# A change to a kernel

A Trainium2 kernel in raw Bass. Each change is traced through the code before it is run; then its result is given, and at the end why.

## The inputs

From the reference program:

~~~python
kernel_name = 'mk_decoder_postln_d1_seqx_r4_9ea57d'
~~~

The reference program's inputs, by name, type and shape:

~~~text
x: float32 [8, 256, 512]
ctx_2048: float32 [8, 256, 512]
mask_BxS2_ik0: int32 [8, 256]
L0_attn_W_Q: float32 [16, 512, 128]
L0_attn_W_K: float32 [16, 512, 128]
L0_attn_W_V: float32 [16, 512, 128]
L0_attn_W_O: float32 [16, 128, 512]
L0_attn_b_Q: float32 [16, 128]
L0_attn_b_K: float32 [16, 128]
L0_attn_b_V: float32 [16, 128]
L0_attn_b_O: float32 [512]
L0_xattn_Wq: float32 [512, 512]
L0_xattn_bq: float32 [512]
L0_xattn_Wk: float32 [512, 512]
L0_xattn_bk: float32 [512]
L0_xattn_Wv: float32 [512, 512]
L0_xattn_bv: float32 [512]
L0_xattn_Wo: float32 [512, 512]
L0_xattn_bo: float32 [512]
L0_xattn_ln_gamma: float32 [512]
L0_xattn_ln_beta: float32 [512]
L0_xattn_residual_scale: float32 []
L0_ffn_w1: float32 [2048, 512]
L0_ffn_b1: float32 [2048]
L0_ffn_gamma: float32 [2048]
L0_ffn_beta: float32 [2048]
L0_ffn_w2: float32 [512, 2048]
L0_ffn_b2: float32 [512]
~~~

## The kernel

This version passes the check below. Parts that the changes do not touch are left out, as marked.

~~~python
import itertools
from contextlib import ExitStack
import concourse.bass as bass
from concourse import mybir
F32 = mybir.dt.float32
F32R = mybir.dt.float32r
BF16 = mybir.dt.bfloat16
F16 = mybir.dt.float16
U8 = mybir.dt.uint8
I32 = mybir.dt.int32
ALU = mybir.AluOpType
ACT = mybir.ActivationFunctionType
AX_X = mybir.AxisListType.X
P = 128
def decoder_layer(nc, T, out):
    B, S, D = T["x"].shape
    HEADS = T["w_self"].shape[0] * 2
    GROUPS = HEADS // 2
    TILES = B * S // P
# ... lines 20 to 28 left out
    F = T["gamma1"].shape[0]
    W_PIECES, W_COLS = T["w_ffn"].shape[0], T["w_ffn"].shape[2]
    FCH = F // P
# ... lines 32 to 34 left out
    with ctx:
# ... lines 36 to 39 left out
        acc = keep("acc", [P, TILES, D])
# ... lines 41 to 49 left out
        psum = ctx.enter_context(nc.psum_tensor("psum", [P, 8 * 512], F32))
        bank = [psum[:, i * 512:(i + 1) * 512] for i in range(8)]
# ... lines 52 to 103 left out
def self_attention(nc, T, env, keep):
# ... lines 105 to 107 left out
    (F, recips, bias_rows, W_PIECES, W_COLS, w_part, w_sum, w_mean, w_inv, ones, rnd, nrnd, w_signs, ROUND) = (
        env[n] for n in ("F recips bias_rows W_PIECES W_COLS w_part w_sum w_mean w_inv ones rnd nrnd w_signs "
                         "ROUND").split())
# ... lines 111 to 119 left out
    psQ, psK, psV, psO, psS0, psS1, psT, psZ = bank
    psS = (psS0, psS1)
    with ExitStack() as ctx:
        def sem(name):
            return keep.enter_context(nc.semaphore(name))
# ... lines 125 to 201 left out
        def live(t, lag):
            return not isinstance(t, int) or 0 <= t - lag < UNITS
# ... lines 204 to 228 left out
        def sync(sp):
# ... lines 230 to 253 left out
            for w in range(PAIRS):
                sp.wait_ge(x_split, (w + 1) * CH)
                sp.dma_start(acc[:, w * CH:(w + 1) * CH, :], x_rows[:, w * CH:(w + 1) * CH, :]).then_inc(acc_in, 16)
# ... lines 257 to 302 left out
        def tensor(pe):
            def three(ps, pairs, chunk_ready=None):
                last = None
                for n, (ah, al, bh, bl) in enumerate(pairs):
# ... lines 307 to 310 left out
                    last = pe.matmul(ps, al, bh, start=False, stop=n == len(pairs) - 1)
# ... lines 312 to 327 left out
            def project_v(t, k):
# ... lines 329 to 332 left out
                for j in range(2):
# ... lines 334 to 336 left out
                    last = three(psV[:, j * 256:(j + 1) * 256],
                                 [(x_hi[:, c, tok], x_lo[:, c, tok], wv[c][0], wv[c][1]) for c in range(CH)])
                last.then_inc(v_proj, 1)
# ... lines 340 to 348 left out
            def turn(u, b):
# ... lines 350 to 353 left out
                for n in range(3):
                    last = pe.transpose(psT[:, n * P:(n + 1) * P], p[:, b, n * P:(n + 1) * P], ident[:])
                last.then_inc(turned, 1)
            def mix(u, k, b):
# ... lines 358 to 365 left out
                last = pe.matmul(psZ[:, o + P:o + S], v[:, w % 2, 2 * b + 1, h * P:(h + 1) * P],
                                 pT[:, b, S:LW], start=False, stop=True)
                if b == 1:
                    last.then_inc(z_mm, 1)
# ... lines 370 to 456 left out
        def vector(dve):
# ... lines 458 to 487 left out
            def scale_weights():
                dve.wait_ge(w_meant, 1)
                nc.vector.tensor_scalar(w_mean[:], psT[:, LW:LW + 2], 1.0 / (W_PIECES // 2 * W_COLS * P), W_EPS,
                                        ALU.mult, ALU.max).then_inc(w_meaned, 1)
                dve.wait_ge(w_meaned, 1)
                nc.vector.reciprocal(w_inv[:], w_mean[:]).then_inc(w_inverted, 1)
            def mask_and_max(u, b):
# ... lines 495 to 498 left out
                nc.vector.scalar_tensor_tensor(s[:, b, :], psS[b][:, 0:LW], SELF_SCALE, tri[:],
                                               ALU.mult, ALU.mult).then_inc(s_ready, 1)
# ... lines 501 to 506 left out
            def rope(t, k, which, g2):
                ps = (psQ, psK)[which]
                dve.wait_ge(qk_proj, t * 2 + which + 1)
                wait(dve, qk_ready, (t - 1) * 2 + which + 1)
                bias = qk_bias[:, which, g2]
                for o, i, tab, dst in ((slice(0, P), slice(0, P), cos, rope_a),
# ... lines 513 to 515 left out
                    last = nc.vector.scalar_tensor_tensor(
# ... lines 517 to 519 left out
                last.then_inc(qk_turned, 1)
            def times_sign(u, b):
                dve.wait_ge(e_ready, u * 2 + b + 1)
                wait(dve, turned, (u - 1) * 2 + b + 1)
                nc.vector.tensor_tensor(p[:, b, :], e[:, b, :], sgn[:, b, :], ALU.mult).then_inc(p_ready, 1)
# ... lines 525 to 546 left out
            def add_output(t, k, j):
# ... lines 548 to 553 left out
                nc.vector.tensor_tensor(tile, o_bank(n + j)[:, :], tile, ALU.add).then_inc(o_added, 1)
# ... lines 555 to 617 left out
        def scalar(act):
            def round_x(w):
                if w > 0:
                    act.wait_ge(xT_in[w], 16)
                for c in range(CH):
                    if w == 0:
                        act.wait_ge(chunk_in[c], 16)
                    nc.scalar.copy(x_hi[:, c, w * W:(w + 1) * W], acc[:, w * CH + c, :]).then_inc(x_rounded, 1)
# ... lines 626 to 660 left out
            def sign_piece(q):
# ... lines 662 to 667 left out
                nc.scalar.activation(raw, raw, ACT.Identity, scale=w_inv[:, of:of + 1], bias=rnd[:]
# ... lines 669 to 671 left out
                nc.scalar.activation(w_sign[:], raw, ACT.Sign, bias=nrnd[:]).then_inc(w_signed, 1)
            def ffn_pieces(t, k, i):
# ... lines 674 to 676 left out
                elif i < SCALED_IN:
                    if k in (6, 1, 2, 3):
                        total_piece(i * 4 + (6, 1, 2, 3).index(k))
                elif i == SCALED_IN:
                    if k in (2, 3):
                        sign_piece(k - 2)
                elif k in (5, 6, 1, 2, 3, 4):
# ... lines 684 to 747 left out
        def gpsimd(pool):
# ... lines 749 to 752 left out
            def split_x(w):
                tok = slice(w * W, (w + 1) * W)
                for c in range(CH):
                    pool.wait_ge(x_rounded, w * CH + c + 1)
                    nc.gpsimd.tensor_tensor(x_lo[:, c, tok], acc[:, w * CH + c, :], x_hi[:, c, tok].bitcast(F32),
                                            ALU.subtract).then_inc(x_split, 1)
            def add_rope(t, k, which):
                pool.wait_ge(qk_turned, t * 2 + which + 1)
                wait(pool, scores, (t - 2) * 2 + 2)
                nc.gpsimd.tensor_tensor(qk[:, k % 2, which, :], rope_a[:, which, :], rope_b[:, which, :],
                                        ALU.add).then_inc(qk_ready, 1)
            def norm(u, b):
                pool.wait_ge(inv_ready, u * 2 + b + 1)
                for rows, cols in ((0, slice(0, P)), (1, slice(P, LW))):
                    n = cols.stop - cols.start
                    last = nc.gpsimd.tensor_tensor(p[:, b, cols], p[:, b, cols],
                                                   inv[:, b, rows:rows + 1].broadcast_to([P, n]), ALU.mult)
                last.then_inc(p_normed, 1)
# ... lines 771 to 780 left out
            def emit(t, k, i):
# ... lines 782 to 796 left out
                elif live(t, 0):
# ... lines 798 to 820 left out
def cross_attention(nc, T, env, keep):
    (acc, ident, bank, psum, o_added, x2_ready, B, CH, D, S, TILES, CROSS_SCALE, LN_EPS, UNITS) = (env[n] for n in (
        "acc ident bank psum o_added x2_ready B CH D S TILES CROSS_SCALE LN_EPS UNITS").split())
# ... lines 824 to 827 left out
    H = P // HEADS_IN
# ... lines 829 to 831 left out
    psS, psA, psP, psO = bank[0:4], bank[4], (bank[5], bank[6]), bank[7]
    LIMIT = 50.0
    v_proj, qk_proj, w_split, s_ready, qk_turned, v_ready, pT_ready, attend_mm = (
        env["shared_sems"][n] for n in "v_proj qk_proj w_split s_ready qk_turned v_ready pT_ready attend_mm".split())
# ... lines 836 to 839 left out
    with ExitStack() as ctx:
        def sem(name):
            return keep.enter_context(nc.semaphore(name))
# ... lines 843 to 850 left out
        x1 = sb("x1", [P, 2, D])
# ... lines 852 to 855 left out
        b_o = sb("b_o", [P, D])
        vb = sb("vb", [P, D])
        ob = sb("ob", [P, D])
        small = sb("xsmall", [P, 32])
        q_bias, k_bias, mask_i, rs_raw = (small[:, lo:hi] for lo, hi in ((0, 4), (4, 8), (8, 24), (24, 25)))
# ... lines 861 to 864 left out
        v = sb("xv", [P, 2, 2, D])
        y = sb("y", [P, 2, 2, D])
# ... lines 867 to 871 left out
        gamma = sb("gamma", [P, D])
        beta = sb("beta", [P, D])
# ... lines 874 to 886 left out
        shift = sb("shift", [P, 3, 2])
# ... lines 888 to 947 left out
        def live(b, back=0):
            return not isinstance(b, int) or 0 <= b - back < B
# ... lines 950 to 976 left out
        def tensor(pe):
            def three(ps, pairs):
                for n, (ah, al, bh, bl) in enumerate(pairs):
                    pe.matmul(ps, ah, bh, start=n == 0, stop=False)
                    pe.matmul(ps, ah, bl, start=False, stop=False)
                    last = pe.matmul(ps, al, bh, start=False, stop=n == len(pairs) - 1)
                return last
            def feature_chunk(ps, first, o, src_hi, src_lo):
                return three(ps[:, 0:S], [(w_hi[:, first + o, c * P:(c + 1) * P], w_lo[:, first + o, c * P:(c + 1) * P],
# ... lines 986 to 996 left out
            def project_k(b, o):
# ... lines 998 to 1001 left out
                elif o == 1:
                    wait(pe, kq_out, b * 8)
                elif o == 2:
# ... lines 1005 to 1007 left out
                ps = psP[(0, 1, 1, 0)[o]]
                feature_chunk(ps, K_, o, c_hi, c_lo).then_inc(kq_mm, 1)
            def project_v(b, j):
# ... lines 1011 to 1019 left out
                tok = slice(j * P, (j + 1) * P)
                three(psP[j][:, :], [(c_hi[:, c, tok], c_lo[:, c, tok], w_hi[:, V_ + c, :], w_lo[:, V_ + c, :])
                                     for c in range(CH)]).then_inc(v_mm, 1)
            def turn_x(b, j):
# ... lines 1024 to 1029 left out
                elif j == 0:
# ... lines 1031 to 1033 left out
                for c in range(CH):
                    last = pe.transpose(turned_x(b, j)[:, c * P:(c + 1) * P],
                                        first_x1(b, j)[:, c * P:(c + 1) * P], ident[:])
                last.then_inc(t_mm, 1)
            def project_q(b, o):
# ... lines 1039 to 1047 left out
                elif o >= 2:
                    pe.wait_ge(kq_out, b * 8 + 4 + (o - 1))
                feature_chunk(psP[o % 2], Q_, o, x_hi, x_lo).then_inc(kq_mm, 1)
            PARTS = ((lambda b: (project_k(b, 0), project_k(b, 1), project_v(b, 0))),
# ... lines 1052 to 1054 left out
            def score(b, par, c):
# ... lines 1056 to 1059 left out
                for kt in range(2):
                    for h in range(HEADS_IN):
                        rows = slice(h * H, (h + 1) * H)
                        last = pe.matmul(psS[h][:, kt * S:(kt + 1) * S], kT[rows, par, c, kt * P:(kt + 1) * P],
                                         qT[rows, par, c, :], start=True, stop=True)
                last.then_inc(s_mm, 1)
            def mix(b, par, c):
# ... lines 1067 to 1075 left out
                for kt in range(HALVES):
                    for h in range(HEADS_IN):
                        last = pe.matmul(psA[h * H:(h + 1) * H, S:2 * S], ones[:],
                                         e[:, c % 2, h, kt * S:(kt + 1) * S], start=kt == 0, stop=kt == 1,
                                         tile_position=(0, h * H))
                last.then_inc(av_mm, 1)
            def output(b, par, j):
# ... lines 1083 to 1091 left out
                tok = slice(j * P, (j + 1) * P)
                three((psP[1] if final else psO)[:, :], [(o_hi[:, par, c, tok], o_lo[:, par, c, tok], w_hi[:, O_ + c, :], w_lo[:, O_ + c, :])
                                  for c in range(CH)]).then_inc(o_mm, 1)
            def emit(b, par):
                for i in range(CH):
# ... lines 1097 to 1113 left out
                    elif i in (1, 2) and live(b, 1):
# ... lines 1115 to 1125 left out
        def first_x1(b, j):
            return acc[:, tile_at(b, j), :] if isinstance(b, int) and b == 0 else x1[:, j, :]
        def vector(dve):
# ... lines 1129 to 1132 left out
            def set_consts():
# ... lines 1134 to 1138 left out
                nc.vector.tensor_scalar(mask[:, :, 1], mask[:, :, 0], -1.0, LIMIT, ALU.add, ALU.mult
                                        ).then_inc(consts, 1)
                nc.vector.tensor_tensor(rs2[:], rs[:], rs[:], ALU.mult).then_inc(consts, 1)
                nc.vector.tensor_scalar(q_bias_s[:], q_bias[:], CROSS_SCALE, None, ALU.mult).then_inc(consts, 1)
                nc.vector.tensor_scalar(less_rs[:], rs[:], -1.0, None, ALU.mult).then_inc(consts, 1)
# ... lines 1144 to 1150 left out
            def norm(b, c):
# ... lines 1152 to 1157 left out
                nc.vector.scalar_tensor_tensor(o32[:, c % 2, :], psA[:, 0:S], 1.0 / (1.0 + 1e-8), inv[:],
                                               ALU.mult, ALU.mult).then_inc(normed, 1)
            def take_v(b, par, j):
                dve.wait_ge(v_mm, b * 2 + j + 1)
                nc.vector.tensor_tensor(v[:, par, j, :], psP[j][:, :], vb[:], ALU.add).then_inc(v_out, 1)
            def take_x(b, j):
                dve.wait_ge(t_rounded, b * 2 + j + 1)
                tok = slice(j * P, (j + 1) * P)
                nc.vector.tensor_tensor(x_lo[:, :, tok], turned_x(b, j)[:, :].rearrange("p (c t) -> p c t", c=CH),
                                        x_hi[:, :, tok].bitcast(F32), ALU.subtract).then_inc(t_out, 1)
            def statistics(n, b, j, src, first_free, done=None):
# ... lines 1169 to 1171 left out
                nc.vector.bn_stats(stats[:, n, j, :], src).then_inc(stat_done[n], 1)
                dve.wait_ge(stat_done[n], i + 1)
                nc.vector.memset(carrier[:], 0.0)
                nc.vector.bn_aggr(mv[:, n, j, :], stats[:, n, j, :]).then_inc(aggr_done[n], 1)
            def guard_variance(n, b):
                dve.wait_ge(aggr_done[n], b * 2 + 2)
                wait(dve, rooted[n], b)
                if n == 1:
                    nc.vector.tensor_scalar(guard[:, n, :], mv[:, n, :, 1], rs2[:], LN_EPS, ALU.mult, ALU.add
                                            ).then_inc(guarded[n], 1)
                else:
                    nc.vector.tensor_scalar(guard[:, n, :], mv[:, n, :, 1], LN_EPS, None, ALU.add
                                            ).then_inc(guarded[n], 1)
            def x1_statistics(b):
                for j in range(2):
                    dve.wait_ge(biased, b * 2 + j + 1)
                    statistics(0, b, j, acc[:, tile_at(b, j), :], (x1_ready, b * 2))
                guard_variance(0, b)
            def take_y(b, par, j):
                dve.wait_ge(o_mm, b * 2 + j + 1)
                wait(dve, summed, b * 2 - 2)
                ps = psP[1] if isinstance(b, int) and (b, j) == (B - 1, 1) else psO
                nc.vector.tensor_tensor(y[:, par, j, :], ps[:, :], ob[:], ALU.add).then_inc(y_out, 1)
# ... lines 1195 to 1198 left out
            def finish_last():
                tile, res = y[:, LPAR, 1, :], acc[:, TILES - 1, :]
                dve.wait_ge(z_done, TILES)
                nc.vector.tensor_tensor(tile, tile, gamma[:], ALU.mult).then_inc(last_step, 1)
                dve.wait_ge(last_step, 1)
                nc.vector.tensor_tensor(tile, tile, beta[:], ALU.add).then_inc(last_step, 1)
                dve.wait_ge(last_step, 2)
                nc.vector.tensor_tensor(res, res, tile, ALU.add).then_inc(last_step, 1)
# ... lines 1207 to 1209 left out
                statistics(2, B - 1, 0, acc[:, TILES - 2, :], (x2_ready, (B - 1) * 2), TILES - 1)
                guard_variance(2, B - 1)
            def sum_statistics(b):
                for j in range(2):
                    dve.wait_ge(summed, b * 2 + j + 1)
                    statistics(2, b, j, acc[:, tile_at(b, j), :], (x2_ready, b * 2))
                guard_variance(2, b)
            def x2_norm(b):
                dve.wait_ge(rooted[2], b + 1)
                for j in range(2):
                    nc.vector.tensor_scalar(acc[:, tile_at(b, j), :], acc[:, tile_at(b, j), :], mv[:, 2, j, 0:1],
                                            rstd[:, 2, j:j + 1], ALU.subtract, ALU.mult).then_inc(x2_ready, 1)
            def x2_max(b):
                for j in range(2):
                    dve.wait_ge(x2_ready, b * 2 + j + 1)
                    nc.vector.tensor_reduce(xmax[:, bass.ds(b * 2 + j, 1)], acc[:, tile_at(b, j), :], AX_X, ALU.max,
# ... lines 1226 to 1281 left out
        def scalar(act):
# ... lines 1283 to 1291 left out
            def take_k(b, par, o):
# ... lines 1293 to 1295 left out
                ps = (psP[0], psA)[o % 2] if b == 0 else psP[(0, 1, 1, 0)[o]]
                nc.scalar.activation(kT[:, par, o, :], ps[:, 0:S], ACT.Identity,
                                     bias=k_bias[:, o:o + 1]).then_inc(kq_out, 1)
            def take_q(b, par, o):
# ... lines 1300 to 1302 left out
                nc.scalar.activation(qT[:, par, o, :], psP[o % 2][:, 0:S], ACT.Identity, scale=CROSS_SCALE,
                                     bias=q_bias_s[:, o:o + 1]).then_inc(kq_out, 1)
            def round_x(b, j):
                act.wait_ge(t_mm, b * 2 + j + 1)
                tok = slice(j * P, (j + 1) * P)
                nc.scalar.copy(x_hi[:, :, tok], turned_x(b, j)[:, :].rearrange("p (c t) -> p c t", c=CH)
                               ).then_inc(t_rounded, 1)
            def keep_x(b, j):
                act.wait_ge(x1_ready, b * 2 + j + 1)
                nc.scalar.copy(acc[:, tile_at(b, j), :], x1[:, j, :])
            def x1_norm(b):
                act.wait_ge(rooted[0], b + 1)
                nc.scalar.activation(less[:, 0, :], rstd[:, 0, :], ACT.Identity, scale=-1.0).then_inc(x1_shifted, 1)
                act.wait_ge(x1_shifted, b * 3 + 1)
                for j in range(2):
                    nc.scalar.activation(shift[:, 0, j:j + 1], mv[:, 0, j, 0:1], ACT.Identity, scale=less[:, 0, j:j + 1]
                                         ).then_inc(x1_shifted, 1)
                act.wait_ge(x1_shifted, b * 3 + 3)
                for j in range(2):
                    nc.scalar.activation(first_x1(b, j), acc[:, tile_at(b, j), :], ACT.Identity, scale=rstd[:, 0, j:j + 1],
                                         bias=shift[:, 0, j:j + 1]).then_inc(x1_ready, 1)
            def scale_y(b, par):
                act.wait_ge(rooted[1], b + 1)
                nc.scalar.activation(rstd_s[:], rstd[:, 1, :], ACT.Identity, scale=rs[:]).then_inc(scaled, 1)
                nc.scalar.activation(less[:, 1, :], rstd[:, 1, :], ACT.Identity, scale=less_rs[:]).then_inc(scaled, 1)
                act.wait_ge(scaled, b * 2 + 2)
                for j in range(2):
                    nc.scalar.activation(shift[:, 1, j:j + 1], mv[:, 1, j, 0:1], ACT.Identity, scale=less[:, 1, j:j + 1]
                                         ).then_inc(z_shifted, 1)
                act.wait_ge(z_shifted, b * 2 + 2)
                for j in range(2):
                    nc.scalar.activation(y[:, par, j, :], y[:, par, j, :], ACT.Identity, scale=rstd_s[:, j:j + 1],
                                         bias=shift[:, 1, j:j + 1]).then_inc(z_done, 1)
            def late_norm(b):
                n = b - (B - 3)
                act.wait_ge(rooted[2], b + 1)
                nc.scalar.activation(less[:, 2, :], rstd[:, 2, :], ACT.Identity, scale=-1.0).then_inc(x2_shifted, 1)
                act.wait_ge(x2_shifted, n * 3 + 1)
                for j in range(2):
                    nc.scalar.activation(shift[:, 2, j:j + 1], mv[:, 2, j, 0:1], ACT.Identity, scale=less[:, 2, j:j + 1]
                                         ).then_inc(x2_shifted, 1)
                act.wait_ge(x2_shifted, n * 3 + 3)
                for j in range(2):
                    tile = acc[:, tile_at(b, j), :]
                    nc.scalar.activation(tile, tile, ACT.Identity, scale=rstd[:, 2, j:j + 1],
                                         bias=shift[:, 2, j:j + 1]).then_inc(x2_ready, 1)
            def exps(b, par, c, kt):
# ... lines 1350 to 1353 left out
                nc.scalar.activation(part, part, ACT.Exp, scale=mask_now[:, par, kt, 0:1],
                                     bias=mask_now[:, par, kt, 1:2]).then_inc(e_ready, 1)
# ... lines 1356 to 1358 left out
            def emit(b, par):
                for i in range(CH):
# ... lines 1361 to 1383 left out
                    if live(nb):
# ... lines 1385 to 1388 left out
                        elif i == 2:
# ... lines 1390 to 1393 left out
                        elif i == 3:
# ... lines 1395 to 1406 left out
        def gpsimd(pool):
# ... lines 1408 to 1420 left out
            def add_bias(b):
                for j in range(2):
                    tile = acc[:, tile_at(b, j), :]
                    nc.gpsimd.tensor_tensor(tile, tile, b_o[:], ALU.add).then_inc(biased, 1)
# ... lines 1425 to 1428 left out
            def finish_y(b, par):
                for j in range(1 if isinstance(b, int) and b == B - 1 else 2):
# ... lines 1431 to 1434 left out
                    nc.gpsimd.tensor_tensor(tile, tile, gamma[:], ALU.mult).then_inc(gammaed, 1)
                    pool.wait_ge(gammaed, b * 2 + j + 1)
                    nc.gpsimd.tensor_tensor(tile, tile, beta[:], ALU.add).then_inc(betaed, 1)
                    pool.wait_ge(betaed, b * 2 + j + 1)
                    nc.gpsimd.tensor_tensor(acc[:, tile_at(b, j), :], acc[:, tile_at(b, j), :], tile, ALU.add
# ... lines 1440 to 1469 left out
            passage.update(split_context=lambda: split_c(0), add_bias=first_bias, root=lambda: root(0, 0, (x1_ready, 0)),
                           split_lows=lambda lo, hi: [split_low(n) for n in LOWS[lo:hi]])
# ... lines 1472 to 1476 left out
def feed_forward(nc, T, out, env, keep):
    (acc, ident, bank, psum, x2_ready, out_done, B, CH, D, F, FCH, TILES, LN_EPS, ROUND, ones, w_part, w_sum, w_mean,
     w_inv, rnd, nrnd, w_signs, xmax, recips, bias_rows) = (env[n] for n in (
         "acc ident bank psum x2_ready out_done B CH D F FCH TILES LN_EPS ROUND ones w_part w_sum w_mean w_inv rnd "
         "nrnd w_signs xmax recips bias_rows").split())
    QMAX = 127.0
    EPS = 1e-5
    psH, psO, psR = bank[0:4], (bank[7], bank[6]), bank[5]
# ... lines 1485 to 1490 stand in the diff
        def sb(name, shape, dt=F32):
            return ctx.enter_context(nc.sbuf_tensor(name, shape, dt))
        w1 = sb("w1", [P, CH, F], BF16)
        gamma = sb("gamma1", [P, F])
        hT = sb("hT", [P, 2, FCH, P], F16)
        w2 = sb("w2", [P, FCH, D], BF16)
        beta = sb("beta1", [P, F])
        kept_o = sb("kept_o", [P, F])
        xs = sb("xs", [P, 2, D])
        b2 = sb("b2", [P, D])
        xq = sb("xq", [P, 2, D], BF16)
        xT = sb("xT", [P, 3, CH, P], BF16)
        ident_b = sb("ident_b", [P, P], BF16)
        small = sb("fsmall", [P, 192])
        hn = sb("hn", [P, 3, F])
        kept_ob = sb("kept_ob", [P, D + 32])
        h = sb("h", [P, 2, F])
        spare = sb("fspare", [P, F])
        hq = sb("hq", [P, 2, F], F16)
        rT = sb("rT", [6, TILES, P], BF16)
        yb = sb("yb", [P, 2, D])
        kept_tail = sb("kept_tail", [P, TAIL])
        xT_ahead = sb("xT_ahead", [P, AHEAD, CH, P], BF16)
        w2_sums = sb("w2_sums", [1, D], F16)
        less_base = sb("less_base", [1, P], F16)
        y_spare = spare[:, 0:D]
        hq_bytes = hq[:].rearrange("p b f -> p (b f)").bitcast(U8).rearrange("p (b f two) -> p b f two", b=2, two=2)
        places = itertools.accumulate((0, 16, 16, 16, 48, 16, 4, 2, 2, 2, 2, 2, 2, 2, 12, 4, 2, 2, 2, 1, 1, 2, 2, 2))
        xg, xsc, xd, xr, hd, gsum, nm, ss, ve, rstd, hmax, hg, hs, ystats, ymv, yv, yr, ym, m_half, shift, ysum, ynm, yss = (
            small[:, at:at + n] for at, n in zip(
                places, (16, 16, 16, 48, 16, 4, 2, 2, 2, 2, 2, 2, 2, 12, 4, 2, 2, 2, 1, 1, 2, 2, 2)))
        one = ones[:].bitcast(BF16)[:, 1:2]
        xr = xr.rearrange("p (c t) -> p c t", c=3)
        gsum, ystats, ymv = (part.rearrange("p (c t) -> p c t", c=2) for part in (gsum, ystats, ymv))
# ... lines 1525 to 1531 stand in the diff
        last_in = sem("hT_last_in")
# ... lines 1533 to 1539 stand in the diff
            return xT_ahead[:, t, :, :] if t < AHEAD else xT[:, t % 3, :, :]
        def load_weights(sp):
            sems = env["shared_sems"]
            sp.wait_ge(sems["kq_mm"], B * 8 - 4)
            sp.wait_ge(sems["xv_mm"], B * 2)
            sp.wait_ge(sems["xw_ready"], 15)
            sp.wait_ge(sems["wo_ready"], 1)
            half = w_signs.shape[0] // 2
            sp.wait_ge(sems["w_kept"], w_signs.shape[0] * 16)
            for n, w in enumerate((w1, w2)):
# ... lines 1550 to 1557 left out
            if t > AHEAD + 2:
                sp.wait_ge(s["f1"], (t - 2) * 4)
            sp.dma_start(turned_x(t), xq[:, t % 2, :], transpose=True).then_inc(xT_in[t % 3], 16)
        def sync(sp):
            def turn_h(t):
                sp.wait_ge(s["hq_ready"], t + 1)
                if t > 1:
# ... lines 1565 to 1578 stand in the diff
            for t in range(1, AHEAD):
                turn_x(sp, t)
            sp.wait_ge(env["shared_sems"]["av_mm"], B * CH)
            sp.wait_ge(s["fconsts"], 1)
            sp.dma_start(less_base[:], T["less_base"]).then_inc(s["fconsts"], 16)
            sp.dma_start(hq[:].rearrange("p b f -> p (b f)"), T["hq_base"].partition_broadcast(P)
                         ).then_inc(s["fconsts"], 16)
# ... lines 1586 to 1592 stand in the diff
            for done in out_done2:
                sp.wait_ge(done, TILES // 2 * 16)
        def tensor(pe):
            def up(t, f):
                if f == 0:
                    pe.wait_ge(xT_in[t % 3], (t // 3 + 1) * 16)
                    if t == 0:
# ... lines 1600 to 1604 left out
                if f % 2 == 0 and t > 0:
                    pe.wait_ge(s["gelu_ready"], (t - 1) * 2 + f // 2 + 1)
                cols = slice(f * 512, (f + 1) * 512)
                for c in range(CH):
                    pe.matmul(psH[f], turned_x(t)[:, c, :], w1[:, c, cols], start=c == 0, stop=False)
                pe.matmul(psH[f], rT[:, t, :], bias_rows[:, cols], start=False, stop=True).then_inc(s["f1"], 1)
            def sum_w2():
                pe.wait_ge(w_in[1], 16)
                pe.wait_ge(s["rT_ready"], 2)
                for k in range(FCH):
                    last = pe.matmul(psR[0:1, :], one, w2[:, k, :], start=k == 0, stop=k == FCH - 1)
                last.then_inc(s["w2_summed"], 1)
            def down(t):
                if t == 0:
                    pe.wait_ge(s["sums_ready"], 1)
                    pe.wait_ge(s["fconsts"], 33)
                if t > 1:
# ... lines 1622 to 1634 stand in the diff
                if t == 7:
                    turn_recips(pe, 2)
                    turn_recips(pe, 3)
                for f in range(4):
                    if live(t):
                        up(t, f)
                if t == 0:
# ... lines 1642 to 1650 left out
        PARTS = ((0, TILES // 2), (TILES // 2, TILES))
        def part_of(t):
            return sum(t >= hi for _, hi in PARTS)
        def consts(dve):
            nc.vector.memset(m_half[:], -0.5)
            nc.vector.memset(shift[:], SHIFT)
            nc.vector.tensor_copy(ident_b[:], ident[:]).then_inc(s["fconsts"], 1)
        def scales(dve, g):
            lo, hi = PARTS[g]
            now, n = slice(lo, hi), hi - lo
            dve.wait_ge(env["x_maxed"], hi)
            nc.vector.tensor_scalar(xg[:, now], xmax[:, now], EPS, 1.0 / QMAX, ALU.max, ALU.mult
# ... lines 1663 to 1665 left out
            nc.vector.tensor_scalar(xd[:, now], xg[:, now], w_mean[:, 0:1], None, ALU.mult).then_inc(s["x_guarded"], 1)
# ... lines 1667 to 1682 left out
        def round_x(pool, t):
            if t in (lo for lo, _ in PARTS):
                pool.wait_ge(s["x_scaled"], part_of(t) + 1)
            nc.gpsimd.tensor_scalar(xs[:, t % 2, :], acc[:, t, :], xsc[:, t:t + 1], ROUND, ALU.mult, ALU.add
                                    ).then_inc(s["xs_ready"], 1)
        def cut_x(pool, t):
# ... lines 1689 to 1691 left out
            nc.gpsimd.tensor_scalar(xq[:, t % 2, :], xs[:, t % 2, :], 1.0, -ROUND, ALU.mult, ALU.add
                                    ).then_inc(s["xq_ready"], 1)
        def turn_recips(pe, j):
# ... lines 1695 to 1700 left out
            ps = psR[:, (j % 2) * 256:(j % 2 + 1) * 256].bitcast(BF16)
            for i in range(4):
                last = pe.transpose(ps[0:6, i * P:(i + 1) * P], recips[:, 4 * j + i, :], ident_b[:])
            last.then_inc(s["r_turned"], 1)
# ... lines 1705 to 1711 left out
        def vector(dve):
            def mean(t):
                dve.wait_ge(s["gelu_ready"], t * 2 + 2)
# ... lines 1715 to 1717 left out
                nc.vector.tensor_scalar(nm[:, p:p + 1], gsum[:, p, 0:1], gsum[:, p, 1:2], -1.0 / F, ALU.add, ALU.mult
                                        ).then_inc(s["mean_ready"], 1)
            def scale_gamma(t):
# ... lines 1721 to 1723 left out
                if t > 2:
                    dve.wait_ge(s["hq_ready"], t - 2)
                p = t % 2
                nc.vector.scalar_tensor_tensor(hn[:, t % 3, :], h[:, p, :], nm[:, p:p + 1], gamma[:], ALU.add, ALU.mult
                                               ).then_inc(s["u_ready"], 1)
            def norm_h(t):
# ... lines 1730 to 1734 left out
                nc.vector.scalar_tensor_tensor(hn[:, t % 3, :], hn[:, t % 3, :], rstd[:, p:p + 1], beta[:],
                                               ALU.mult, ALU.add).then_inc(s["hn_ready"], 1)
            def scale_h(t):
                p = t % 2
                dve.wait_ge(s["hn_ready"], t + 1)
                nc.vector.tensor_reduce(hmax[:, p:p + 1], hn[:, t % 3, :], AX_X, ALU.max, apply_absolute_value=True
# ... lines 1741 to 1744 left out
                nc.vector.tensor_scalar(hg[:, p:p + 1], hmax[:, p:p + 1], EPS, 1.0 / QMAX, ALU.max, ALU.mult
                                        ).then_inc(s["h_guarded"], 1)
                dve.wait_ge(s["h_guarded"], 2 * t + 2)
                if t > 1:
                    dve.wait_ge(s["hq_ready"], t - 1)
                nc.vector.reciprocal(hs[:, p:p + 1], hg[:, p:p + 1]).then_inc(s["h_scaled"], 1)
            def take_y(t):
                p = t % 2
                dve.wait_ge(s["f2"], t + 1)
                dve.wait_ge(s["d2_ready"], t + 1)
# ... lines 1755 to 1777 stand in the diff
                dve.wait_ge(s["y_rooted"], t + 1)
                dve.wait_ge(s["y_normed"], t)
                nc.vector.tensor_scalar(yb[:, p, :], yb[:, p, :], ymv[:, p, 0:1], yr[:, p:p + 1],
                                        ALU.subtract, ALU.mult).then_inc(s["y_normed"], 1)
            tail = env["tail"]
            for t in range(TILES + 3):
# ... lines 1784 to 1796 left out
                if t == 4:
                    tail["x2_max"](B - 2)
                    tail["finish"]()
                if t == 5:
                    tail["x2_max"](B - 1)
                    scales(dve, 1)
                if live(t):
# ... lines 1804 to 1810 stand in the diff
                act.wait_ge(s["f1"], t * 4 + half * 2 + 2)
                if t > 1:
                    act.wait_ge(s["u_ready"], t - 1)
                p = t % 2
                nc.scalar.activation(h[:, p, half * 1024:(half + 1) * 1024], psum[:, half * 1024:(half + 1) * 1024],
                                     ACT.Gelu, scale=xd[:, t:t + 1], accum_out=gsum[:, p, half:half + 1]
                                     ).then_inc(s["gelu_ready"], 1)
            def square(t):
# ... lines 1819 to 1821 left out
                    act.wait_ge(s["vared"], t - 1)
                nc.scalar.activation(spare[:], h[:, p, :], ACT.Square, bias=nm[:, p:p + 1], accum_out=ss[:, p:p + 1]
                                     ).then_inc(s["squared"], 1)
            def round_h(t):
                p = t % 2
                act.wait_ge(s["h_scaled"], t + 1)
                if t == 0:
# ... lines 1829 to 1836 stand in the diff
                nc.scalar.copy(w2_sums[:], psR[0:1, :]).then_inc(s["sums_ready"], 1)
            def spread_y(t):
                p = t % 2
                act.wait_ge(s["y_ready"], t + 1)
                if t > 1:
                    act.wait_ge(s["y_centred"], t - 1)
                nc.scalar.activation(ynm[:, p:p + 1], ysum[:, p:p + 1], ACT.Identity, scale=-1.0 / D
                                     ).then_inc(s["y_spread"], 1)
                act.wait_ge(s["y_spread"], 2 * t + 1)
                nc.scalar.activation(y_spare, yb[:, p, :], ACT.Square, bias=ynm[:, p:p + 1], accum_out=yss[:, p:p + 1]
                                     ).then_inc(s["y_spread"], 1)
            def norm_y(t):
                p = t % 2
                act.wait_ge(s["y_centred"], t + 1)
                nc.scalar.activation(yb[:, p, :], yb[:, p, :], ACT.Identity, scale=yr[:, p:p + 1], bias=ym[:, p:p + 1]
                                     ).then_inc(s["y_normed"], 1)
# ... lines 1853 to 1880 left out
        def gpsimd(pool):
            pool.wait_ge(s["fconsts"], 1)
            def bias_acc(t):
# ... lines 1884 to 1886 left out
                nc.gpsimd.tensor_tensor(acc[:, t, :], acc[:, t, :], b2[:], ALU.add).then_inc(s["acc_biased"], 1)
            def root_h(t):
                p = t % 2
                pool.wait_ge(s["squared"], t + 1)
                nc.gpsimd.tensor_scalar(ve[:, p:p + 1], ss[:, p:p + 1], 1.0 / F, LN_EPS, ALU.mult, ALU.add
# ... lines 1892 to 1894 left out
                    pool.wait_ge(s["hn_ready"], t - 1)
                nc.gpsimd.tensor_tensor(rstd[:, p:p + 1], ve[:, p:p + 1], m_half[:], ALU.pow).then_inc(s["rooted"], 1)
            def scale_out(t):
                p = t % 2
                pool.wait_ge(s["h_guarded"], 2 * t + 2)
                nc.gpsimd.tensor_tensor(hd[:, t:t + 1], hg[:, p:p + 1], w_mean[:, 1:2], ALU.mult
                                        ).then_inc(s["d2_ready"], 1)
# ... lines 1902 to 1908 stand in the diff
                    pool.wait_ge(s["y_spread"], 2 * t + 2)
                    nc.gpsimd.tensor_scalar(yv[:, p:p + 1], yss[:, p:p + 1], 1.0 / D, LN_EPS, ALU.mult, ALU.add
                                            ).then_inc(s["y_guarded"], 1)
                pool.wait_ge(s["y_guarded"], t + 1)
                if t > 1:
                    pool.wait_ge(s["y_normed"], t - 1)
# ... lines 1915 to 1918 left out
                nc.gpsimd.tensor_scalar(ym[:, p:p + 1], ynm[:, p:p + 1], 1.0, yr[:, p:p + 1], ALU.mult, ALU.mult
# ... lines 1920 to 1946 left out
def kernel(**inputs):
# ... lines 1948 to 1952 left out
    B, S, D = x.shape
    H, _, E = a["L0_attn_W_Q"].shape
    C = D // P
# ... lines 1956 to 1962 left out
    wo = a["L0_attn_W_O"].reshape(H // 2, 2, E, D)
    w_self = np.stack([wq[:, 0], wk[:, 0], wv[:, 0], wv[:, 1], wq[:, 1], wk[:, 1], wo[:, 0], wo[:, 1]], axis=1)
    def out_chunks(w):
        return w.reshape(C, P, C, P).transpose(0, 3, 2, 1).reshape(C, P, D)
    def in_chunks(w):
        return w.T.reshape(C, P, D)
# ... lines 1969 to 1974 left out
    arrays = {
# ... lines 1976 to 1985 left out
        "less_base": np.full((1, P), -1664.0, np.float16),
        "w_ffn": np.stack([a["L0_ffn_w1"].T.reshape(C, P, -1).transpose(1, 0, 2).reshape(P, 8, -1),
                           a["L0_ffn_w2"].T.reshape(-1, P, D).transpose(1, 0, 2).reshape(P, 8, -1)]
# ... lines 1989 to 2001 left out
    for name, value in arrays.items():
        value = np.ascontiguousarray(value)
        feeds[name + "_dram"] = value
        T[name] = nc.dram_tensor(name + "_dram", value.shape, mybir.dt.from_np(value.dtype), kind="ExternalInput").ap()
    out = nc.dram_tensor("out_dram", (B, S, D), F32, kind="ExternalOutput").ap()
# ... lines 2007 to 2010 left out
~~~

## The check

Each version is built for the chip and then run in the instruction-level simulator with its race detector on. The run must end, and the outputs must be finite and agree with the reference within bounds. A version can fail by a data race, a semaphore race, a deadlock, NaN or inf, wrong values, a read of memory that it has not written, or a refusal by the build. The simulator fills memory that was never written with NaN and refuses most reads of bytes that still belong to an earlier tile.

## Change 1, to the kernel above

~~~diff
--- before.py
+++ after.py
@@ -1485,6 +1485,7 @@
     AHEAD = 7
     TAIL = 8152
     SHIFT = 128.0
+    YSTATS = 130
     with ExitStack() as ctx:
         def sem(name):
             return keep.enter_context(nc.semaphore(name))
@@ -1525,7 +1526,7 @@
         names = ("fconsts x_guarded x_scaled r_set r_split r_turned rT_ready xs_ready xq_ready f1 "
                  "gelu_ready mean_ready u_ready squared vared rooted hn_ready h_guarded h_scaled d2_ready "
                  "hq_ready w2_summed sums_ready f2 acc_biased y_ready y_stat y_spread y_guarded y_rooted y_centred "
-                 "y_normed last_half").split()
+                 "y_normed last_parts").split()
         s = {n: sem("f_" + n) for n in names}
         w_in = [sem(f"w{n + 1}_in") for n in range(2)]
         small_in = sem("rows3_in")
@@ -1533,7 +1534,7 @@
         out_done2 = [out_done, sem("out_done1")]
         xT_in = [sem(f"xT_in_{i}") for i in range(3)]
         hT_in = [sem(f"hT_in_{i}") for i in range(2)]
-        HALF = FCH // 2
+        HALF, QUARTER = FCH // 2, FCH // 4
         def live(t):
             return 0 <= t < TILES
         def turned_x(t):
@@ -1565,14 +1566,27 @@
                     sp.wait_ge(s["f2"], t - 1)
                 if t == 0:
                     sp.wait_ge(env["shared_sems"]["xo_mm"], TILES)
-                if t < TILES - 1:
-                    sp.dma_start(hT[:, t % 2, :, :], hq[:, t % 2, :], transpose=True).then_inc(hT_in[t % 2], 16)
-                    return
-                sp.dma_start(hT[:, t % 2, 0:HALF, :], hq[:, t % 2, 0:F // 2], transpose=True
-                             ).then_inc(hT_in[t % 2], 16)
-                sp.wait_ge(s["last_half"], 1)
-                sp.dma_start(hT[:, t % 2, HALF:FCH, :], hq[:, t % 2, F // 2:F], transpose=True
-                             ).then_inc(last_in, 16)
+                sp.dma_start(hT[:, t % 2, :, :], hq[:, t % 2, :], transpose=True).then_inc(hT_in[t % 2], 16)
+            def turn_part(t, lo, hi, landed):
+                sp.dma_start(hT[:, t % 2, lo:hi, :], hq[:, t % 2, lo * P:hi * P], transpose=True).then_inc(landed, 16)
+            def turn_halves():
+                t = TILES - 2
+                sp.wait_ge(s["last_parts"], 1)
+                sp.wait_ge(s["f2"], t - 1)
+                turn_part(t, 0, HALF, hT_in[t % 2])
+                sp.wait_ge(s["hq_ready"], t + 1)
+                turn_part(t, HALF, FCH, last_in)
+            def turn_parts():
+                t = TILES - 1
+                sp.wait_ge(s["last_parts"], 2)
+                sp.wait_ge(s["f2"], t - 1)
+                turn_part(t, 0, QUARTER, hT_in[t % 2])
+                sp.wait_ge(s["last_parts"], 3)
+                sp.wait_ge(hT_in[(t - 1) % 2], TILES // 2 * 16)
+                turn_part(t, QUARTER, HALF, hT_in[(t - 1) % 2])
+                sp.wait_ge(s["hq_ready"], t + 1)
+                sp.wait_ge(last_in, 16)
+                turn_part(t, HALF, FCH, last_in)
             def put_y(t):
                 sp.wait_ge(s["y_normed"], t + 1)
                 sp.dma_start(T["out"][t], yb[:, t % 2, :]).then_inc(out_done2[t % 2], 16)
@@ -1586,7 +1600,11 @@
             for t in range(TILES + 5):
                 if t + 2 >= AHEAD and live(t + 2):
                     turn_x(sp, t + 2)
-                if live(t - 2):
+                if t == TILES:
+                    turn_halves()
+                elif t == TILES + 1:
+                    turn_parts()
+                elif live(t - 2):
                     turn_h(t - 2)
                 if live(t - 4):
                     put_y(t - 4)
@@ -1622,13 +1640,33 @@
                     pe.wait_ge(s["y_ready"], t - 1)
                 else:
                     pe.wait_ge(env["shared_sems"]["y_out"], TILES - 1 + t)
+                if t == TILES - 1:
+                    down_columns(t)
+                    return
                 pe.matmul(psO[t % 2], less_base[:], w2_sums[:], start=True, stop=False)
                 pe.wait_ge(hT_in[t % 2], (t // 2 + 1) * 16)
                 for k in range(FCH):
-                    if t == TILES - 1 and k == HALF:
+                    if t == TILES - 2 and k == HALF:
                         pe.wait_ge(last_in, 16)
                     last = pe.matmul(psO[t % 2], hT[:, t % 2, k, :], w2[:, k, :], start=False, stop=k == FCH - 1)
                 last.then_inc(s["f2"], 1)
+            def down_columns(t):
+                for n in range(2):
+                    cols = slice(n * D // 2, (n + 1) * D // 2)
+                    ps = (psO[t % 2], psH[0])[n]
+                    if n == 1:
+                        pe.wait_ge(s["gelu_ready"], TILES * 2)
+                    pe.matmul(ps[:, cols], less_base[:], w2_sums[:, cols], start=True, stop=False)
+                    if n == 0:
+                        pe.wait_ge(hT_in[t % 2], (t // 2 + 1) * 16)
+                    for k in range(FCH):
+                        if n == 0 and k == QUARTER:
+                            pe.wait_ge(hT_in[(t - 1) % 2], (TILES // 2 + 1) * 16)
+                        if n == 0 and k == HALF:
+                            pe.wait_ge(last_in, 32)
+                        last = pe.matmul(ps[:, cols], hT[:, t % 2, k, :], w2[:, k, cols], start=False,
+                                         stop=k == FCH - 1)
+                    last.then_inc(s["f2"], 1)
             tail = env["tail"]
             pe.wait_ge(env["shared_sems"]["clipped"], TILES * 4)
             for t in range(TILES + 3):
@@ -1755,23 +1793,33 @@
                 dve.wait_ge(s["acc_biased"], t + 1)
                 if t > 1:
                     dve.wait_ge(out_done2[p], t // 2 * 16)
-                last = t == TILES - 1
                 if t > 1:
                     dve.wait_ge(s["y_spread"], 2 * t - 3)
+                if t == TILES - 1:
+                    take_columns(t)
+                    return
                 nc.vector.scalar_tensor_tensor(yb[:, p, :], psO[p], hd[:, t:t + 1], acc[:, t, :], ALU.mult, ALU.add,
-                                               accum_out=None if last else ysum[:, p:p + 1]).then_inc(s["y_ready"], 1)
-                if not last:
-                    return
-                dve.wait_ge(s["y_ready"], t + 1)
-                nc.vector.bn_stats(ystats[:, p, :], yb[:, p, :]).then_inc(s["y_stat"], 1)
-                dve.wait_ge(s["y_stat"], 1)
-                nc.vector.bn_aggr(ymv[:, p, :], ystats[:, p, :]).then_inc(s["y_stat"], 1)
-            def last_half():
+                                               accum_out=ysum[:, p:p + 1]).then_inc(s["y_ready"], 1)
+            def take_columns(t):
+                p = t % 2
+                for n in range(2):
+                    cols = slice(n * D // 2, (n + 1) * D // 2)
+                    dve.wait_ge(s["f2"], t + 1 + n)
+                    nc.vector.scalar_tensor_tensor(yb[:, p, cols], (psO[p], psH[0])[n][:, cols], hd[:, t:t + 1], acc[:, t, cols],
+                                                   ALU.mult, ALU.add).then_inc(s["y_ready"], 1)
+                    dve.wait_ge(s["y_ready"], t + 1 + n)
+                    nc.vector.bn_stats(ystats[:, n, :], yb[:, p, cols]).then_inc(s["y_stat"], 1)
+                dve.wait_ge(s["y_stat"], 2)
+                nc.vector.bn_aggr(ymv[:, p, :], small[:, YSTATS:YSTATS + 12]).then_inc(s["y_stat"], 1)
+            def last_parts():
                 t = TILES - 1
                 dve.wait_ge(s["h_scaled"], t + 1)
                 dve.wait_ge(hT_in[t % 2], t // 2 * 16)
-                nc.vector.tensor_scalar(hq_bytes[:, t % 2, F // 2:F, 0], hn[:, t % 3, F // 2:F], hs[:, t % 2:t % 2 + 1],
-                                        SHIFT, ALU.mult, ALU.add).then_inc(s["last_half"], 1)
+                dve.wait_ge(s["hq_ready"], t)
+                for n in range(2):
+                    cols = slice(n * QUARTER * P, (n + 1) * QUARTER * P)
+                    nc.vector.tensor_scalar(hq_bytes[:, t % 2, cols, 0], hn[:, t % 3, cols], hs[:, t % 2:t % 2 + 1],
+                                            SHIFT, ALU.mult, ALU.add).then_inc(s["last_parts"], 1)
             def norm_last():
                 t = TILES - 1
                 p = t % 2
@@ -1804,7 +1852,7 @@
                     norm_h(t)
                     scale_h(t)
                 if t == TILES - 1:
-                    last_half()
+                    last_parts()
             norm_last()
         def scalar(act):
             def gelu(t, half):
@@ -1829,8 +1877,11 @@
                     act.wait_ge(s["fconsts"], 33)
                 if t > 1:
                     act.wait_ge(hT_in[p], t // 2 * 16)
-                n = F // 2 if t == TILES - 1 else F
-                nc.scalar.activation(hq_bytes[:, p, 0:n, 0], hn[:, t % 3, 0:n], ACT.Identity, scale=hs[:, p:p + 1],
+                if t == TILES - 2:
+                    nc.scalar.activation(hq_bytes[:, p, 0:F // 2, 0], hn[:, t % 3, 0:F // 2], ACT.Identity,
+                                         scale=hs[:, p:p + 1], bias=shift[:]).then_inc(s["last_parts"], 1)
+                cols = slice(F // 2 if t >= TILES - 2 else 0, F)
+                nc.scalar.activation(hq_bytes[:, p, cols, 0], hn[:, t % 3, cols], ACT.Identity, scale=hs[:, p:p + 1],
                                      bias=shift[:]).then_inc(s["hq_ready"], 1)
             def take_sums():
                 act.wait_ge(s["w2_summed"], 1)
@@ -1902,7 +1953,7 @@
             def centre_y(t):
                 p = t % 2
                 if t == TILES - 1:
-                    pool.wait_ge(s["y_stat"], 2)
+                    pool.wait_ge(s["y_stat"], 3)
                     nc.gpsimd.tensor_scalar(yv[:, p:p + 1], ymv[:, p, 1:2], LN_EPS, 1.0, ALU.add, ALU.mult
                                             ).then_inc(s["y_guarded"], 1)
                 else:
~~~

### Trace

**1. The hunks.**
- h1: `YSTATS = 130`, a column of `small`.
- h2: semaphore `last_half` is renamed `last_parts`.
- h3: `QUARTER = FCH // 4`.
- h4/h5 (SP): `turn_h` now serves tiles 0 to 13. `turn_halves` takes tile 14 and `turn_parts` tile 15, using `hT`, `hq`, `hT_in[0/1]` and `last_in`.
- h6 (PE): `down(14)` waits `last_in` at HALF. `down_columns(15)` writes `psO[1]` (bank 6) and `psH[0]` (bank 0), with two `f2` increments.
- h7/h8 (DVE): `take_columns` and `last_parts`; touches `yb`, `ystats`, `ymv`, `y_ready`, `y_stat`, `hq`.
- h9 (ACT): `round_h` is split for tile 14 and takes only the upper half for tile 15.
- h10 (Pool): the `y_stat` wait becomes 3.

**2. Sizes.** `up` uses four blocks of 512, so F=2048, FCH=16, HALF=8, QUARTER=4. `gelu` reads 1024 columns per half. A bank holds 512 fp32 and D=512 fits the `psO` use. `xg` has 16 columns and `rT` is indexed by tile; TILES=16 is taken for the numbers below.

**3. Is 130 the column of `ystats`?** Running sums of the `places` tuple are 0, 16, 32, 48, 96, 112, 116, 118, 120, 122, 124, 126, 128, 130, 142. The fourteenth name, `ystats`, starts at 130 and is 12 wide. With c=2, row n=0 is 130:136 and row n=1 is 136:142. `small[:, YSTATS:YSTATS + 12]` therefore covers exactly two six-number groups, both written by the two `bn_stats`. Each group describes 256 elements, so equal-weight aggregation gives the mean and variance of 512.

**4. Which bytes of `hq` are written for tiles 14 and 15?** Tile 14, slot 0: ACT writes 0:1024 (inc `last_parts`), then 1024:2048 (inc `hq_ready` to 15). Tile 15, slot 1: DVE writes 0:512 and 512:1024; ACT's `cols` is 1024:2048 (inc `hq_ready` to 16). Nothing is missed or doubled. The overwrite of slot 1 needs tile 13's transpose finished: `hT_in[1]` ≥ 15//2*16 = 112, seven transposes (1, 3, …, 13), and both ACT and DVE wait for it. Slot 0 for tile 14 waits `hT_in[0]` ≥ 112, tiles 0 to 12.

**5. Can mixed increments meet a `last_parts` wait wrongly?** ACT adds one and DVE two. SP's `wait_ge(s["last_parts"], 1)` must mean ACT's write. DVE first executes `dve.wait_ge(s["hq_ready"], t)` with t=15, met only by ACT's second instruction of `round_h(14)`, behind the first in ACT's strict FIFO. So value 1 is always ACT's, and 2 and 3 are DVE's two in order. That line closes it.

**6. Does that new DVE wait make a cycle?** It needs `round_h(14)`: `h_scaled` ≥ 15, given by `scale_h(14)` earlier on DVE, and tile 12's transpose. Tile 12's transpose on SP needs `hq_ready` 13 and `f2` 11, both earlier work. The ACT emission order is left out. `last_parts` already needs `h_scaled` 16, hence `gelu` and `square` of tile 15. A cycle would require ACT to place `round_h(14)` behind something needing DVE work after `last_parts`; no printed line shows that.

**7. SP order.** At t=16 `turn_halves` runs, then `put_y(12)`. At t=17 `turn_parts` runs, then `put_y(13)`. Tile t-2 is 14 and 15 there, so neither is turned twice. `turn_parts` needs `last_parts` 3, `f2` 14, `hT_in[0]` 128, `hq_ready` 16 and `last_in` 16. `f2` 14 is `down(13)`, which needs `y_ready` 12, take_y(11). take_y(11) needs out_done of `put_y(9)`, issued earlier. take_y(15) needs `put_y(13)`, issued after `turn_parts`, but `turn_parts` does not need take_y(15). No ring appears.

**8. `hT_in` and `last_in` counts.**
- Tile 14's first half brings `hT_in[0]` from 112 to 128; `down(14)` waits (14//2+1)*16=128.
- Its second half brings `last_in` to 16, and PE waits 16 at k=8.
- Tile 15's first quarter brings `hT_in[1]` from 112 to 128. The earlier seven landed, since `f2` ≥ 14 follows `down(13)`'s wait.
- The second quarter goes on `hT_in[0]` only after SP waits `TILES // 2 * 16` = 128, so 144 is unambiguous and PE waits (8+1)*16=144.
- The last half goes on `last_in` only after SP waits 16; PE waits 32.

The Trainium skill's page on DMA warns that two transfers in flight on one semaphore can meet a wait early; each reuse here has its predecessor awaited.

**9. `hT` reuse and transposes.** Slot 0 for tile 14 needs `down(12)`: `f2` ≥ 13 is waited. Slot 1 for tile 15 needs `down(13)`: `f2` ≥ 14 is waited. The parts address 4, 4 and 8 chunks of 128, matching 512, 512 and 1024 columns of 2-byte data. The printed transposes all issue from SP, one stream, so the two-stream corruption does not arise between them.

**10. PSUM in `down_columns`.** n=0: `psO[1]` columns 0:256; its last reader is take_y(13), and `y_ready` ≥ 14 was waited. n=1: `psH[0]` columns 256:512, after `gelu_ready` ≥ 32, the last gelu of both halves; `up(15)` precedes on PE. Could DVE collide while reading the first columns? It reads bank 6 while PE writes bank 0; different banks. Each group opens with `start=True` alone in its bank, then 16 accumulating matmuls, so the flag-clearing hazard of the Trainium skill's PSUM page has no second open group to hurt. Output shapes are [128,256] with `w2_sums[:, cols]` and `w2[:, k, cols]`, all 256. Chunks for n=1 all landed during n=0.

**11. `take_columns`.** `f2` reaches 16 after n=0 and 17 after n=1; DVE waits 16 and 17. Each `scalar_tensor_tensor` has one PSUM input. `y_ready` becomes 16 then 17, each awaited before `bn_stats`, so same-engine read-after-write is covered. `y_stat` becomes 1, 2; DVE waits 2, `bn_aggr` makes 3; Pool waits 3. `ymv` is thus ready for `centre_y`. `norm_last` reads both halves of `yb` behind `y_rooted`, downstream of `y_stat` 3. Earlier `yb[:, 1]` use is released by `out_done2[1]` ≥ 112.

**12. Higher totals.** `f2` and `y_ready` now end at 17. Printed waits on them are thresholds at or below their former tile counts, satisfied in the same engine order, so the extra increments come last and disturb none.

**13. Weighing.** No fault stands. The riskiest new access is the second quarter of tile 15, transposed on tile 14's semaphore; `sp.wait_ge(hT_in[(t - 1) % 2], TILES // 2 * 16)` closes it. The mixed `last_parts` counter is next, closed by the `hq_ready` wait. Residual doubt lies in the unseen ACT order and the builder's view of a 12-column `bn_aggr` input. The forecast is a pass.

Verdict before the run: it passes the check (chance of passing: 87 in 100).

### Result

The version passed the check. It also gave the right result on a Trainium2 chip.

## Why change 1 passed

A near version failed with a data race:

~~~text
PsumBankConflict: PSUM bank conflict (core 0): DVE READ(psum) and the earlier PE WRITE(psum) both use PSUM bank 6, partitions 0-31, and nothing orders them: the earlier instruction is PE instruction #7378 and engine DVE is only synchronized with PE instructions through #7361.
Prior Instruction I-6273 :  PE Matmult out=[dt.float32@psum_set+3328:[[4096, 128], [1, 256]]] in=[dt.bfloat16@w2_set+7936:[[8192, 128], [1, 256]], dt.float16@hT_set+3968:[[4096, 128], [1, 128]]] start_tensor_calc=False stop_tensor_calc=True tile_size=(128, 128) tile_position=(0, 0)  update:S[f_f2]++1
[cut]
~~~

From that version to this one:

~~~diff
--- before.py
+++ after.py
@@ -1654,5 +1654,8 @@
                 for n in range(2):
                     cols = slice(n * D // 2, (n + 1) * D // 2)
-                    pe.matmul(psO[t % 2][:, cols], less_base[:], w2_sums[:, cols], start=True, stop=False)
+                    ps = (psO[t % 2], psH[0])[n]
+                    if n == 1:
+                        pe.wait_ge(s["gelu_ready"], TILES * 2)
+                    pe.matmul(ps[:, cols], less_base[:], w2_sums[:, cols], start=True, stop=False)
                     if n == 0:
                         pe.wait_ge(hT_in[t % 2], (t // 2 + 1) * 16)
@@ -1662,5 +1665,5 @@
                         if n == 0 and k == HALF:
                             pe.wait_ge(last_in, 32)
-                        last = pe.matmul(psO[t % 2][:, cols], hT[:, t % 2, k, :], w2[:, k, cols], start=False,
+                        last = pe.matmul(ps[:, cols], hT[:, t % 2, k, :], w2[:, k, cols], start=False,
                                          stop=k == FCH - 1)
                     last.then_inc(s["f2"], 1)
@@ -1803,5 +1806,5 @@
                     cols = slice(n * D // 2, (n + 1) * D // 2)
                     dve.wait_ge(s["f2"], t + 1 + n)
-                    nc.vector.scalar_tensor_tensor(yb[:, p, cols], psO[p][:, cols], hd[:, t:t + 1], acc[:, t, cols],
+                    nc.vector.scalar_tensor_tensor(yb[:, p, cols], (psO[p], psH[0])[n][:, cols], hd[:, t:t + 1], acc[:, t, cols],
                                                    ALU.mult, ALU.add).then_inc(s["y_ready"], 1)
                     dve.wait_ge(s["y_ready"], t + 1 + n)
~~~

The riskiest place is the last tile's output, split into two column halves so that DVE can read the first half while PE computes the second. In the near version both halves went to `psO[t % 2]`, bank 6 for t = 15. The message names a PE write at 3328 = 6·512 + 256, which is columns 256 to 511 of bank 6, as the earlier access. It says DVE was ordered only through PE instruction #7361, before #7378. DVE's `dve.wait_ge(s["f2"], t + 1 + n)` with n = 0 released it after the first half only, and the 17 instructions from #7361 to #7378 are the second half's 17 matmuls, so its read is the first half's. Disjoint columns do not help: the Trainium skill's PSUM page says that two engines may not use one bank and quadrant at once, and the message applies this.

Now `ps = (psO[t % 2], psH[0])[n]` sends the second half to bank 0, and DVE's operand follows. Bank 0 was last read by the gelu of the last tile, so `pe.wait_ge(s["gelu_ready"], TILES * 2)` waits for all 32 increments before PE overwrites it. DVE's read of bank 0 waits for `f2` at 17, after PE's final matmul.

The trace in hindsight. The forecast was right. Step 10 decided it: DVE reads bank 6 while PE writes bank 0, and `gelu_ready` at 32 frees bank 0. The near version confirms that risk, though step 13 ranked a transpose semaphore as the riskiest access instead.

Step 12 is false where it says "Printed waits on them are thresholds at or below their former tile counts": with TILES = 16, `take_columns` waits at n = 1 for 17 on both `f2` and `y_ready`. Step 11 had these right, and both are met by the new increments.

Step 2 infers TILES = 16 from printed shapes. Step 6 rested on the left-out ACT order; the pass settles that no cycle arose, and settles the 12-column `bn_aggr` input too.

To carry over. When one matmul output is split so that another engine reads the first part while TensorE computes the second, check that the parts lie in different PSUM banks or different quadrants, and that a wait covers the last reader of any borrowed bank.
